# A change to a kernel

A Trainium2 kernel in raw Bass. Each change is traced through the code before it is run; then its result is given, and at the end why.

## The inputs

From the reference program:

~~~python
kernel_name = 'mk_flamingo_gated_d4_seqx_r8_02ba48'
~~~

The reference program's inputs, by name, type and shape:

~~~text
x: float32 [16, 64, 256]
ctx_2048: float32 [16, 64, 256]
itok_BxS_0_1023: int32 [16, 64]
mask_BxS2_bk0: bool [16, 64]
g_xattn: float32 [4]
g_ffn: float32 [4]
L0_xattn_Wq: float32 [512, 64]
L0_xattn_Wkv: float32 [1024, 64]
L0_xattn_Wout: float32 [64, 512]
L0_xattn_bout: float32 [64]
L0_ffn_W_up: float32 [16, 448, 256]
L0_ffn_W_gate: float32 [16, 448, 256]
L0_ffn_W_down: float32 [16, 256, 448]
L0_ffn_gate_inp: float32 [16, 256]
L1_xattn_W_kvc: float32 [256, 64]
L1_xattn_W_dq: float32 [256, 96]
L1_xattn_W_uq: float32 [96, 2048]
L1_xattn_W_qr: float32 [96, 1024]
L1_xattn_W_uk: float32 [64, 2048]
L1_xattn_W_kr: float32 [64, 64]
L1_xattn_W_uv: float32 [64, 2048]
L1_xattn_W_o: float32 [2048, 256]
L1_ffn_gate_w: float32 [32, 256]
L1_ffn_gate_b: float32 [32]
L1_ffn_w_gate: float32 [32, 256, 128]
L1_ffn_b_gate: float32 [32, 128]
L1_ffn_w_up: float32 [32, 256, 128]
L1_ffn_b_up: float32 [32, 128]
L1_ffn_w_down: float32 [32, 128, 256]
L1_ffn_b_down: float32 [32, 256]
L2_ffn_classifier_w: float32 [12, 256]
L2_ffn_e_score_correction_bias: float32 [12]
L2_ffn_gate_w: float32 [8, 128, 256]
L2_ffn_up_w: float32 [8, 128, 256]
L2_ffn_down_w: float32 [8, 256, 128]
L3_xattn_ln_w: float32 [256]
L3_xattn_ln_b: float32 [256]
L3_xattn_wq: float32 [2048, 256]
L3_xattn_wq_scale: float32 []
L3_xattn_q_in_scale: float32 [256]
L3_xattn_wqx: float32 [2048, 256]
L3_xattn_wqx_scale: float32 []
L3_xattn_qx_in_scale: float32 [256]
L3_xattn_wk: float32 [1024, 256]
L3_xattn_wk_scale: float32 []
L3_xattn_k_in_scale: float32 [256]
L3_xattn_wv: float32 [1024, 256]
L3_xattn_wv_scale: float32 []
L3_xattn_v_in_scale: float32 [256]
L3_xattn_w_kv_x: float32 [2048, 256]
L3_xattn_qln_w: float32 [128]
L3_xattn_qln_b: float32 [128]
L3_xattn_kln_w: float32 [128]
L3_xattn_kln_b: float32 [128]
L3_xattn_qxln_w: float32 [128]
L3_xattn_qxln_b: float32 [128]
L3_xattn_kxln_w: float32 [128]
L3_xattn_kxln_b: float32 [128]
L3_xattn_wproj: float32 [256, 4096]
L3_xattn_proj_w_scale: float32 []
L3_xattn_proj_in_scale: float32 []
L3_xattn_proj_smooth: float32 [4096]
L3_ffn_w_gate: float32 [256, 1024]
L3_ffn_w_up: float32 [256, 1024]
L3_ffn_w_down: float32 [1024, 256]
~~~

## The kernel

This version passes the check below. Parts that the changes do not touch are left out, as marked.

~~~python
from contextlib import ExitStack
import concourse.bass as bass
from concourse import mybir
F32 = mybir.dt.float32
BF16 = mybir.dt.bfloat16
I32 = mybir.dt.int32
U32 = mybir.dt.uint32
U8 = mybir.dt.uint8
U16 = mybir.dt.uint16
ALU = mybir.AluOpType
ACT = mybir.ActivationFunctionType
X = mybir.AxisListType.X
P = 128
TOKENS, D = 1024, 256
TILES = TOKENS // P
S = 64
BATCHES = TOKENS // S
EPS = 1e-5
BANK = 512
def repeat(ap, axis, n):
    wide = ap.unsqueeze(axis)
    shape = list(wide.shape)
    shape[axis] = n
    return wide.to_broadcast(shape)
def r32(ap):
    return ap.bitcast(mybir.dt.float32r)
PRODUCTS = ((0, 0), (0, 1), (1, 0))
def tile_of(t, i):
    return t[:, bass.ts(i, 1), :].rearrange("p a n -> p (a n)")
class Steps:
    def __init__(self, eng, sem):
        self.eng, self.sem, self.n, self.turn = eng, sem, 0, 0
    def link(self, ins):
        ins.then_inc(self.sem, 1)
        self.n += 1
        self.eng.wait_ge(self.sem, self.turn + self.n)
    def loop(self, i, per_turn):
        self.turn, self.first, self.per_turn = i * per_turn, self.n, per_turn
    def end(self, turns):
        assert self.n == self.first + self.per_turn, (self.n - self.first)
        self.n, self.turn = self.first + turns * self.per_turn, 0
class Counter:
    def __init__(self, sem, base):
        self.sem, self.base = sem, base
class Kit:
    def __init__(self, nc, ctx, ins, out):
        self.nc, self.ctx, self.ins, self.out = nc, ctx, ins, out
        self.top, self.shared = 0, {}
        self.psum = ctx.enter_context(nc.psum_tensor("psum", [P, 8, BANK], F32))
    def sb(self, name, shape, dt=F32):
        return self.ctx.enter_context(self.nc.sbuf_tensor(name, shape, dt))
    def local(self, name, shape, dt=F32):
        size = 4 if dt in (F32, I32, U32) else 2 if dt == BF16 else 1
        for n in shape[1:]:
            size *= n
        t = self.nc.alloc_sbuf_tensor_at(name, shape, dt, offset=self.base + self.top)
        self.top += (size + 31) // 32 * 32
        assert self.base + self.top <= 229000, (name, self.base + self.top)
        return t
    def sem(self, name):
        return self.ctx.enter_context(self.nc.semaphore(name))
    def counter(self, name, total):
        if name not in self.shared:
            self.shared[name] = [self.sem(name), 0]
        sem, base = self.shared[name]
        self.shared[name][1] += total
        return Counter(sem, base)
    def bank(self, i, n=BANK):
        return self.psum[:, i, 0:n]
    def banks(self, i, k):
        return self.psum[:, i:i + k, :].rearrange("p k n -> p (k n)")
def norm_stage(k, feature_major, parts=None):
    stats_ready = k.counter("norm_stats_ready", 1)
    root_ready = k.counter("norm_root_ready", 1)
    rows_ready = k.counter("norm_rows_ready", TILES)
    turned = k.counter("norm_turned", TILES if feature_major else 0)
    copied = k.counter("norm_copied", TILES if feature_major and not parts else 0)
    PAIR = 2 * P
    x, xn, xnT, psum = k.x, k.xn, k.xnT, k.psum
    def vector(v, st):
        for t in range(TILES):
            ins = v.bn_stats(k.bn[:, t, :], x[:, t, :])
        st.link(ins)
        for t in range(TILES):
            ins = v.bn_aggr(k.mean_var[:, t, :], k.bn[:, t, :])
        st.link(ins)
        v.tensor_scalar(k.var[:, :], k.mean_var[:, :, 1], EPS, None, ALU.add).then_inc(stats_ready.sem, 1)
        v.wait_ge(root_ready.sem, root_ready.base + 1)
        for t in range(TILES):
            v.tensor_scalar(xn[:, t, :], x[:, t, :], k.mean_var[:, t, 0:1], k.rstd[:, t:t + 1],
                            ALU.subtract, ALU.mult).then_inc(rows_ready.sem, 1)
        v.wait_ge(rows_ready.sem, rows_ready.base + TILES)
        if parts:
            both, high, low = parts
            for m in range(TILES // 2):
                c = slice(m * PAIR, (m + 1) * PAIR)
                v.wait_ge(high.sem, high.base + m + 1)
                v.tensor_tensor(r32(both[:, 1, :, c]), psum[:, m, :].rearrange("p (h n) -> p h n", h=2), both[:, 0, :, c],
                                ALU.subtract).then_inc(low.sem, 1)
        elif feature_major:
            v.wait_ge(copied.sem, copied.base + TILES)
    def gpsimd(g):
        g.wait_ge(stats_ready.sem, stats_ready.base + 1)
        g.tensor_tensor(k.rstd[:, :], k.var[:, :], k.minus_half[:, :], ALU.pow).then_inc(root_ready.sem, 1)
    def scalar(a):
        if parts:
            both, high, low = parts
            for m in range(TILES // 2):
                a.wait_ge(turned.sem, turned.base + 2 * m + 2)
                a.copy(r32(both[:, 0, :, m * PAIR:(m + 1) * PAIR]), psum[:, m, :].rearrange("p (h n) -> p h n", h=2)
                       ).then_inc(high.sem, 1)
        elif feature_major:
            for t in range(TILES):
                a.wait_ge(turned.sem, turned.base + t + 1)
                a.copy(xnT[:, :, t * P:(t + 1) * P], psum[:, t % 2, 0:2 * P].rearrange("p (h n) -> p h n", h=2)
                       ).then_inc(copied.sem, 1)
            a.wait_ge(copied.sem, copied.base + TILES)
    def tensor(pe):
        pe.wait_ge(rows_ready.sem, rows_ready.base + (1 if feature_major else TILES))
        if parts:
            for t in range(TILES):
                pe.wait_ge(rows_ready.sem, rows_ready.base + t + 1)
                for h in range(2):
                    at = h * PAIR + (t % 2) * P
                    ins = pe.transpose(psum[:, t // 2, at:at + P], xn[:, t, h * P:(h + 1) * P], k.ident[:, :])
                ins.then_inc(turned.sem, 1)
        elif feature_major:
            for t in range(TILES):
                pe.wait_ge(rows_ready.sem, rows_ready.base + t + 1)
                if t >= 2:
                    pe.wait_ge(copied.sem, copied.base + t - 1)
                for h in range(2):
                    ins = pe.transpose(psum[:, t % 2, h * P:(h + 1) * P], xn[:, t, h * P:(h + 1) * P], k.ident[:, :])
                ins.then_inc(turned.sem, 1)
            pe.wait_ge(copied.sem, copied.base + TILES)
    return dict(vector=vector, gpsimd=gpsimd, scalar=scalar, tensor=tensor)
def l0_attention(k):
    nc, psum, ins, gate = k.nc, k.psum, k.ins, k.gate
    HEADS, HD = 8, 64
    UNITS = 4 * HEADS
    TURNS, DEPTH = TILES // 2, 8
    k.top = 0
    wq = k.local("l0_wq", [HD, HEADS, P])
    wk = k.local("l0_wk", [HD, HEADS, HD])
# ... lines 145 to 152 stand in the diff
    t_sb = k.local("l0_t", [P, 2, 2, 4, 256])
    u_sb = k.local("l0_u", [P, 2, 2, HEADS, HD + 1])
    probs = k.local("l0_probs", [P, 2, 2, 256])
    probs_t = k.local("l0_probs_t", [P, 2, 2, 256])
    nmax = k.local("l0_nmax", [P, 2, 2])
    rsum = k.local("l0_rsum", [P, 2, 4])
    scaled = k.local("l0_scaled", [P, 2, HEADS, HD])
    out_t = k.local("l0_out_t", [P, 2, 2, P])
    upd = k.local("l0_upd", [P, 256])
    w_in, ctx_in = k.sem("l0_w_in"), [k.sem("l0_ctx_in0"), k.sem("l0_ctx_in1")]
# ... lines 163 to 168 stand in the diff
    pv_done, half_read = k.sem("l0_pv_done"), k.sem("l0_half_read")
    out_ready, out_turned, x_added = k.sem("l0_out_ready"), k.sem("l0_out_turned"), k.sem("l0_x_added")
    def head(i, g, lag=0):
        return not isinstance(i, int) or 0 <= UNITS * i + g - lag < TURNS * UNITS
    def later(i, g, n):
        return not isinstance(i, int) or UNITS * i + g >= n
    def next_batch(i, g):
        n = g // HEADS + 1
        return n if not isinstance(i, int) or 4 * i + n < 4 * TURNS else None
    def all_stages(eng, stage, loop=lambda i: None, end=lambda: None):
        for g in range(DEPTH):
            stage(0, g)
        with eng.Fori(0, TURNS - 1) as i:
            loop(i)
            for g in range(DEPTH, DEPTH + UNITS):
                stage(i, g)
            end()
        for g in range(DEPTH, DEPTH + UNITS):
            stage(TURNS - 1, g)
    def sync(sp):
        for dst, name in ((wq, "l0_wq"), (wk, "l0_wk"), (wv, "l0_wv"), (wo, "l0_wo"), (bout, "l0_bout")):
            sp.dma_start(dst[:], ins[name]).then_inc(w_in, 16)
        def load_ctx(t, s):
            for b in range(2):
                src = ins["ctx"][bass.ts(t * 2 + b, 1)].rearrange("a s d -> (a s) d")
                for half in range(2):
                    sp.dma_start(ctx2[64 * half:64 * half + 64, s, b, :], src).then_inc(ctx_in[s], 16)
        for s in range(2):
            load_ctx(s, s)
        with sp.Fori(0, TILES // 2 - 1) as i:
            for s in range(2):
                sp.wait_ge(x_added, 2 * i + s + 2)
                load_ctx(2 * i + 2 + s, s)
    def gpsimd(g):
        g.memset(a_pad[:], 0.0).then_inc(zeroed, 1)
        g.memset(u_sb[:], 1.0).then_inc(zeroed, 1)
# ... lines 205 to 210 stand in the diff
            g.tensor_tensor(r32(ctx_parts[:, s, 1]), ctx2[:, s, :, :], ctx_parts[:, s, 0], ALU.subtract
                            ).then_inc(ctx_split, 1)
        split(0, 0, 0)
        split(1, 1, 0)
        with g.Fori(0, TILES // 2 - 1) as i:
            split(2 * i + 2, 0, i + 1)
            split(2 * i + 3, 1, i + 1)
    def tensor(pe):
        pe.wait_ge(w_in, 5 * 16)
        for h in range(HEADS):
            c = slice(h * HD, (h + 1) * HD)
# ... lines 222 to 253 stand in the diff
            for it in range(2):
                for m, (tp, cp) in enumerate(PRODUCTS):
                    last = pe.matmul(psum[:, g % 2, 256 * it:256 * it + 256],
                                     r32(t_sb[r, n % 2, tp, h // 2, it * P:(it + 1) * P]), r32(ctx_parts[r, s, cp, b, :]),
                                     start=(m == 0), stop=(m == 2))
            last.then_inc(sim_ready, 1)
        def turn(i, g):
            pe.wait_ge(probs_ready, UNITS * i + g + 1)
            if later(i, g, 2):
                pe.wait_ge(turn_copied, UNITS * i + g - 1)
            for jt in range(2):
                for it in range(2):
                    last = pe.transpose(psum[:, 2 + g % 2, 256 * jt + it * P:256 * jt + (it + 1) * P],
                                        probs[:, g % 2, it, jt * P:(jt + 1) * P], k.ident[:, :])
            last.then_inc(turned, 1)
        def pv(i, g):
            n, h = divmod(g, HEADS)
            pe.wait_ge(turn_copied, UNITS * i + g + 1)
            if h == 0:
                pe.wait_ge(u_copied, 4 * i + n + 1)
            if h % 4 == 0 and later(i, g, 1):
                pe.wait_ge(half_read, 8 * i + g // 4)
            for it in range(2):
                for jt in range(2):
                    last = pe.matmul(psum[:, 4 + it, 65 * (h % 4):65 * (h % 4) + 65],
                                     probs_t[:, g % 2, jt, it * P:(it + 1) * P], u_sb[:, n % 2, jt, h, :],
                                     start=(jt == 0), stop=(jt == 1))
            last.then_inc(pv_done, 1)
        def turn_out(i, s, made):
            pe.wait_ge(out_ready, 2 * i + s + 1)
            pe.wait_ge(u_copied, made)
            for it in range(2):
                last = pe.transpose(psum[:, 6, it * P:(it + 1) * P], out_t[:, s, it, :], k.ident[:, :])
            last.then_inc(out_turned, 1)
        def stage(i, g):
            if head(i, g):
                sim(i, g)
            if head(i, g, 1):
                turn(i, g - 1)
            if head(i, g, 2):
                pv(i, g - 2)
            n = next_batch(i, g)
            if g % HEADS == 2 and n is not None:
                t_of(i, n)
            if g % HEADS == 4 and n is not None:
                u_of(i, n)
            if g in (22, 38):
                turn_out(i, g // 38, 4 * i + (g // HEADS + 2 if n is not None else 4))
        t_of(0, 0)
        u_of(0, 0)
        all_stages(pe, stage)
    def vector(v, st):
        v.sem_inc(x_added, 1)
        def normalise(i, half):
            n, hf = divmod(half, 2)
            v.wait_ge(pv_done, UNITS * i + 4 * half + 4)
            pair = psum[:, 4:6, 0:260].rearrange("p k (h o) -> p k h o", h=4)
            st.link(v.reciprocal(rsum[:, :, :], pair[:, :, :, HD]))
            for it in range(2):
                last = v.tensor_tensor(scaled[:, it, 4 * hf:4 * hf + 4, :], pair[:, it, :, 0:HD],
                                       repeat(rsum[:, it, :], 2, HD), ALU.mult)
            last.then_inc(half_read, 1)
            if hf == 1:
                v.wait_ge(half_read, 8 * i + half + 1)
                s, b = n // 2 % 2, n % 2
                for it in range(2):
                    last = v.tensor_reduce(out_t[:, s, it, b * HD:(b + 1) * HD],
                                           scaled[:, it, :, :].rearrange("p h o -> p o h"), X, ALU.add)
                if b == 1:
                    last.then_inc(out_ready, 1)
        def add(i, s):
            v.wait_ge(out_turned, 2 * i + s + 1)
            st.link(v.tensor_scalar(upd[:, :], psum[:, 6, 0:256], bout[:, 0:1], gate, ALU.add, ALU.mult))
            xt = tile_of(k.x, 2 * i + s)
            v.tensor_tensor(xt, xt, upd[:, :], ALU.add).then_inc(x_added, 1)
            v.wait_ge(x_added, 2 * i + s + 2)
        def t_low(i, n):
            v.wait_ge(t_high, 4 * i + n + 1)
            v.tensor_tensor(r32(t_sb[:, n % 2, 1, :, :].rearrange("p a n -> p (a n)")), k.banks(6, 2),
                            t_sb[:, n % 2, 0, :, :].rearrange("p a n -> p (a n)"), ALU.subtract).then_inc(t_copied, 1)
        def stage(i, g):
            if head(i, g):
                v.wait_ge(sim_ready, UNITS * i + g + 1)
                if later(i, g, 2):
                    v.wait_ge(probs_ready, UNITS * i + g - 1)
                v.tensor_reduce(nmax[:, g % 2, :], psum[:, g % 2, :].rearrange("p (t j) -> p t j", t=2), X,
                                ALU.max, negate=True).then_inc(nmax_ready, 1)
            if head(i, g, 1):
                v.wait_ge(turned, UNITS * i + g)
                if later(i, g, 3):
                    v.wait_ge(pv_done, UNITS * i + g - 2)
                v.tensor_copy(probs_t[:, (g - 1) % 2, :, :].rearrange("p a n -> p (a n)"),
                              k.bank(2 + (g - 1) % 2)).then_inc(turn_copied, 1)
            if head(i, g, 2) and (g - 2) % 4 == 3:
                normalise(i, (g - 2) // 4)
            n = next_batch(i, g)
            if g % HEADS == 3 and n is not None:
# ... lines 351 to 364 stand in the diff
            a.copy(r32(t_sb[:, n % 2, 0, :, :].rearrange("p a n -> p (a n)")), k.banks(6, 2)).then_inc(t_high, 1)
        def u_copy(i, n):
            a.wait_ge(u_done, 4 * i + n + 1)
            for jt in range(2):
                last = a.copy(u_sb[:, n % 2, jt, :, 0:HD], psum[:, 6 + jt, :].rearrange("p (h o) -> p h o", h=HEADS))
            last.then_inc(u_copied, 1)
        def stage(i, g):
            if head(i, g):
                a.wait_ge(nmax_ready, UNITS * i + g + 1)
                if later(i, g, 2):
                    a.wait_ge(turned, UNITS * i + g - 1)
                for it in range(2):
                    last = a.activation(probs[:, g % 2, it, :], psum[:, g % 2, 256 * it:256 * it + 256], ACT.Exp,
                                        bias=nmax[:, g % 2, it:it + 1])
                last.then_inc(probs_ready, 1)
            n = next_batch(i, g)
            if g % HEADS == 2 and n is not None:
                t_copy(i, n)
            if g % HEADS == 4 and n is not None:
                u_copy(i, n)
        t_copy(0, 0)
        u_copy(0, 0)
        all_stages(a, stage)
    return dict(sync=sync, gpsimd=gpsimd, tensor=tensor, vector=vector, scalar=scalar)
def top_mask(v, st, k, scores, E, top, buf):
    for t in range(TILES):
        ins = v.max(buf["top8"][:, t, :], scores[:, t, :])
    st.link(ins)
    for t in range(TILES):
        ins = v.max_index(buf["place"][:, t, :], buf["top8"][:, t, :], scores[:, t, :])
    st.link(ins)
    st.link(v.tensor_copy(buf["place_f"][:, :, :], buf["place"][:, :, :]))
    mask, hit = buf["mask"], buf["hit"]
    for j in range(top):
        st.link(v.tensor_tensor(mask[:, :, :] if j == 0 else hit[:, :, :], repeat(k.iota[:, 0:E], 1, TILES),
                                repeat(buf["place_f"][:, :, j], 2, E), ALU.is_equal))
        if j:
            st.link(v.tensor_tensor(mask[:, :, :], mask[:, :, :], hit[:, :, :], ALU.add))
def routed_ffn(k, name, E, H, HT, top, kind):
    nc, psum, ins, gate = k.nc, k.psum, k.ins, k.gate
    LOGITS = {"l0": E, "l1": E, "l2": 12}[kind]
    NU = HT * 2
    k.top = 0
    w_gu = k.local(name + "_w_gu", [P, 2, 2, 2, HT * H])
    w_dn = k.local(name + "_w_dn", [H, 2, HT, D])
    w_gu2 = k.local(name + "_w_gu2", [P, 2, 2, 2, 2, HT * H])
    w_dn2 = k.local(name + "_w_dn2", [H, 2, 2, HT, D])
    xnT2 = k.local(name + "_xnT2", [P, 2, 2, TOKENS])
    hid2 = k.local(name + "_hid2", [H, 2, 2, HT, TOKENS])
    hid = k.local(name + "_hid", [H, 2, 512])
    act_sb = k.local(name + "_act", [H, 2, 512])
    gate_w = k.local(name + "_gate_w", [P, 2, P])
    gate_w2 = k.local(name + "_gate_w2", [P, 2, 2, P])
    logits_t = k.local(name + "_logits_t", [P, TOKENS])
    logits = k.local(name + "_logits", [P, TILES, LOGITS])
    shifted = k.local(name + "_shifted", [P, TILES, LOGITS])
    buf = dict(top8=k.local(name + "_top8", [P, TILES, 8]), place=k.local(name + "_place", [P, TILES, 8], U32),
               place_f=k.local(name + "_place_f", [P, TILES, 8]), mask=k.local(name + "_mask", [P, TILES, LOGITS]),
               hit=k.local(name + "_hit", [P, TILES, LOGITS]))
    total = k.local(name + "_total", [P, TILES])
    w_all = k.local(name + "_w_all", [P, LOGITS, TILES])
    w_cur = k.local(name + "_w_cur", [P, 2, TILES])
    w_cur_a = k.local(name + "_w_cur_a", [P, 2, TILES])
    weighted = k.local(name + "_weighted", [P, 2, TILES // 2, D])
    if kind == "l1":
        gate_b = k.local(name + "_gate_b", [P, E])
        bias = k.local(name + "_bias", [H, E, 2])
        bias_cur = k.local(name + "_bias_cur", [H, 2, 2])
        b_down = k.local(name + "_b_down", [E, D])
        w_turned = k.local(name + "_w_turned", [E, TOKENS])
        glu_in = k.local(name + "_glu_in", [H, 2, 512])
        glu = k.local(name + "_glu", [H, 512])
        up_sb = k.local(name + "_up", [H, 2, 512])
    if kind == "l2":
        score_b = k.local(name + "_score_b", [P, LOGITS])
        biased = k.local(name + "_biased", [P, TILES, LOGITS])
        passed = k.local(name + "_passed", [P, TILES, D])
    n_small = {"l0": 1, "l1": 4, "l2": 2}[kind]
    small_in = k.counter("ffn_small_in", 16 * n_small)
    w_in = [k.counter(f"ffn_w_in{s}", 16 * (E // 2)) for s in range(2)]
# ... lines 445 to 455 left out
    xn_high, xn_low = k.counter("ffn_xn_high", TILES // 2), k.counter("ffn_xn_low", TILES // 2)
# ... lines 457 to 467 left out
    def sync(sp):
        for dst, src in small:
            sp.dma_start(dst, src).then_inc(small_in.sem, 16)
# ... lines 471 to 488 left out
    def tensor(pe):
        pe.wait_ge(small_in.sem, small_in.base + 16 * n_small)
        pe.wait_ge(gate_low.sem, gate_low.base + 1)
        for n in range(2):
            pe.wait_ge(xn_low.sem, xn_low.base + 2 * n + 2)
            for m, (xp, wp, h) in enumerate((a, b, h) for h in range(2) for a, b in PRODUCTS):
                last = pe.matmul(psum[:, 4 + n, :], r32(gate_w2[:, wp, h, :]), r32(xnT2[:, xp, h, n * 512:n * 512 + 512]),
# ... lines 496 to 502 left out
        def gate_up(e, s):
            pe.wait_ge(gu_low.sem, gu_low.base + e + 1)
            for u in range(NU):
                ht, nh = divmod(u, 2)
                if not (isinstance(e, int) and NU * e + u < 2):
                    pe.wait_ge(banks_read.sem, banks_read.base + NU * e + u - 1)
                for g in range(2):
                    for m, (wp, xp, h) in enumerate((a, b, h) for h in range(2) for a, b in PRODUCTS):
                        last = pe.matmul(psum[0:H, 2 * (u % 2) + g, :], r32(w_gu2[:, s, wp, h, g, ht * H:(ht + 1) * H]),
                                         r32(xnT2[:, xp, h, nh * 512:nh * 512 + 512]), start=(m == 0), stop=(m == 5))
                last.then_inc(gu_ready.sem, 1)
        def down(e, s):
            pe.wait_ge(w_dn_low.sem, w_dn_low.base + e + 1)
            pe.wait_ge(hid_low.sem, hid_low.base + NU * e + NU)
            for pair in range(4):
# ... lines 518 to 521 left out
                for half in range(2):
                    t = 2 * pair + half
                    for m, (hp, wp, ht) in enumerate((a, b, ht) for ht in range(HT) for a, b in PRODUCTS):
                        last = pe.matmul(psum[:, 4 + pair, D * half:D * half + D],
                                         r32(hid2[:, s, hp, ht, t * P:(t + 1) * P]), r32(w_dn2[:, s, wp, ht, :]),
# ... lines 527 to 549 left out
    def vector(v, st):
        v.sem_inc(dn_ready.sem, 4)
        def token_weights():
# ... lines 553 to 562 left out
            if kind == "l2":
                st.link(v.tensor_reduce(total[:, :], logits[:, :, :], X, ALU.max))
                v.tensor_tensor(shifted[:, :, :], logits[:, :, :], repeat(total[:, :], 2, LOGITS), ALU.subtract
# ... lines 566 to 577 left out
                st.link(v.tensor_tensor(passed[:, :, :], k.xn[:, :, :], repeat(total[:, :], 2, D), ALU.mult))
                st.link(v.tensor_tensor(k.x[:, :, :], k.x[:, :, :], passed[:, :, :], ALU.add))
            else:
                top_mask(v, st, k, logits, LOGITS, top, buf)
                v.tensor_tensor(shifted[:, :, :], logits[:, :, :], repeat(buf["top8"][:, :, 0], 2, LOGITS), ALU.subtract
# ... lines 583 to 596 left out
        def hidden(e, s):
            if kind == "l1":
                st.link(v.tensor_copy(bias_cur[:, s, :], bias[:, bass.ts(e, 1), :].rearrange("p a b -> p (a b)")))
            for u in range(NU):
                ht, nh = divmod(u, 2)
                dst = hid[:, u % 2, :]
                if not (isinstance(e, int) and NU * e + u < 2):
                    v.wait_ge(hid_low.sem, hid_low.base + NU * e + u - 1)
                g_bank, u_bank = psum[0:H, 2 * (u % 2), :], psum[0:H, 2 * (u % 2) + 1, :]
                if kind == "l1":
# ... lines 607 to 613 left out
                    v.scalar_tensor_tensor(dst, up_sb[:, u, :], 8.0, glu[:, :], ALU.min, ALU.mult).then_inc(hid_ready.sem, 1)
                    v.wait_ge(hid_ready.sem, hid_ready.base + NU * e + u + 1)
                else:
                    v.wait_ge(act_ready.sem, act_ready.base + NU * e + u + 1)
                    v.tensor_tensor(dst, act_sb[:, u % 2, :], u_bank, ALU.mult).then_inc(hid_ready.sem, 1)
# ... lines 619 to 651 left out
    def run(eng, prepare_gate_up, prepare_down, unit, add, after_first=lambda: None):
        def expert(e, s, turn):
            for u in range(NU):
                if u == (NU // 2 if HT > 1 else 0) and not (isinstance(e, int) and e == E - 1):
# ... lines 656 to 669 left out
    def scalar(a):
        def prepare_gate_up(e, s, turn):
            a.wait_ge(w_in[s].sem, w_in[s].base + 16 * (turn + 1))
            if not (isinstance(e, int) and e < 2):
                a.wait_ge(gu_ready.sem, gu_ready.base + NU * (e - 1))
            a.copy(r32(w_gu2[:, s, 0]), w_gu[:, s]).then_inc(gu_high.sem, 1)
        def prepare_down(e, s, turn):
            a.wait_ge(w_dn_in[s].sem, w_dn_in[s].base + 16 * (turn + 1))
            if not (isinstance(e, int) and e == 0):
                a.wait_ge(dn_ready.sem, dn_ready.base + 4 * e)
            a.copy(r32(w_dn2[:, s, 0]), w_dn[:, s]).then_inc(w_dn_high.sem, 1)
        def unit(e, s, u):
# ... lines 682 to 685 left out
            else:
                a.wait_ge(gu_ready.sem, gu_ready.base + NU * e + u + 1)
                if not (isinstance(e, int) and NU * e + u < 2):
# ... lines 689 to 691 left out
            a.copy(r32(hid2[:, s, 0, ht, nh * 512:nh * 512 + 512]), hid[:, u % 2, :]).then_inc(hid_high.sem, 1)
        def add(e, s):
            a.copy(w_cur_a[:, s, :], w_all[:, bass.ts(e, 1), :].rearrange("p a t -> p (a t)")).then_inc(w_cur_a_ready.sem, 1)
# ... lines 695 to 704 left out
        a.copy(r32(gate_w2[:, 0]), gate_w[:, :, :]).then_inc(gate_high.sem, 1)
        prepare_gate_up(0, 0, 0)
        for n in range(2):
            a.wait_ge(logits_t_ready.sem, logits_t_ready.base + n + 1)
            a.copy(logits_t[:, n * 512:n * 512 + 512], psum[:, 4 + n, :]).then_inc(logits_t_copied.sem, 1)
# ... lines 710 to 717 left out
    def gpsimd(g):
        def prepare_gate_up(e, s, turn):
            g.wait_ge(gu_high.sem, gu_high.base + e + 1)
            g.tensor_tensor(r32(w_gu2[:, s, 1]), w_gu[:, s], w_gu2[:, s, 0], ALU.subtract).then_inc(gu_low.sem, 1)
        def prepare_down(e, s, turn):
            g.wait_ge(w_dn_high.sem, w_dn_high.base + e + 1)
            g.tensor_tensor(r32(w_dn2[:, s, 1]), w_dn[:, s], w_dn2[:, s, 0], ALU.subtract).then_inc(w_dn_low.sem, 1)
        def unit(e, s, u):
            ht, nh = divmod(u, 2)
            c = slice(nh * 512, nh * 512 + 512)
            g.wait_ge(hid_high.sem, hid_high.base + NU * e + u + 1)
            g.tensor_tensor(r32(hid2[:, s, 1, ht, c]), hid[:, u % 2, :], hid2[:, s, 0, ht, c], ALU.subtract
# ... lines 730 to 735 left out
        g.tensor_tensor(r32(gate_w2[:, 1]), gate_w[:, :, :], gate_w2[:, 0], ALU.subtract).then_inc(gate_low.sem, 1)
        prepare_gate_up(0, 0, 0)
        run(g, prepare_gate_up, prepare_down, unit, add)
    return dict(sync=sync, gpsimd=gpsimd, tensor=tensor, vector=vector, scalar=scalar, parts=(xnT2, xn_high, xn_low))
# ... lines 740 to 745 left out
def l2_attention(k):
    psum, ins, gate = k.psum, k.ins, k.gate
# ... lines 748 to 763 left out
    def tensor(pe):
        for b in range(BATCHES):
            t, r, c = b // 2, slice(64 * (b % 2), 64 * (b % 2) + 64), slice(b * S, (b + 1) * S)
# ... lines 767 to 776 left out
        for b in range(BATCHES):
            t, r = b // 2, slice(64 * (b % 2), 64 * (b % 2) + 64)
# ... lines 779 to 781 left out
    def vector(v, st):
# ... lines 783 to 785 left out
        st.link(v.tensor_scalar(off[:, :, :], mask[:, :, :], 1.0, -NEG, ALU.subtract, ALU.mult))
# ... lines 787 to 791 left out
        v.tensor_tensor(probs[:, :, :], probs[:, :, :], repeat(stat[:, :], 2, S), ALU.subtract
# ... lines 793 to 801 left out
    def scalar(a):
# ... lines 803 to 805 left out
        a.copy(probs_t[:, :], psum[0:S, 3:5, :].rearrange("p a n -> p (a n)")).then_inc(turn_copied, 1)
    return dict(sync=sync, tensor=tensor, vector=vector, scalar=scalar)
def l1_attention(k):
    psum, ins, gate = k.psum, k.ins, k.gate
# ... lines 810 to 855 left out
    def sync(sp):
        for dst, name in loads:
            sp.dma_start(dst, ins[name]).then_inc(loaded, 16)
    def tensor(pe):
# ... lines 860 to 875 left out
        for b in range(BATCHES):
            for half in (slice(0, S), slice(S, P)):
# ... lines 878 to 893 left out
        for h in range(H):
            r = slice(64 * (h // 2 % 2), 64 * (h // 2 % 2) + 64)
# ... lines 896 to 900 left out
        def queries(t, s, hf):
            pe.wait_ge(cur_ready, t + 1)
            if not (isinstance(t, int) and t == 0 and hf == 0):
# ... lines 904 to 911 left out
        def scores(t, s):
            pe.wait_ge(q_abs_copied, 2 * t + 2)
            pe.wait_ge(q_roped, 2 * t + 2)
            for b in range(2):
                for hp in range(HP):
                    last = pe.matmul(psum[:, 4 + b, hp * S:(hp + 1) * S],
                                     q[:, s, b, 2 * hp:2 * hp + 2, :].rearrange("p h n -> p (h n)"),
# ... lines 919 to 934 left out
        def project_out(t, s):
            pe.wait_ge(av_copied, 2 * t + 2)
            for hp in range(HP):
                last = pe.matmul(psum[:, 6, 0:D], o_cat[:, hp, :, :].rearrange("p b n -> p (b n)"), b2[:, hp, :],
                                 start=(hp == 0), stop=(hp == HP - 1))
# ... lines 940 to 957 left out
    def gpsimd(g):
# ... lines 959 to 962 left out
        def stage(t, s):
            if not (isinstance(t, int) and t < 2):
# ... lines 965 to 974 left out
    def vector(v, st):
# ... lines 976 to 980 left out
        st.link(v.tensor_tensor(off[:, :, :], repeat(k.iota64[:, :], 1, BATCHES), repeat(seg[:, :], 2, S), ALU.subtract))
        st.link(v.tensor_scalar(good[:, :, :], off[:, :, :], 0.0, None, ALU.is_le))
        st.link(v.scalar_tensor_tensor(good[:, :, :], off[:, :, :], -8.0, good[:, :, :], ALU.is_ge, ALU.mult))
        st.link(v.tensor_scalar(off[:, :, :], good[:, :, :], 1.0, -NEG, ALU.subtract, ALU.mult))
        def roped(dst, plain_banks, swapped_banks):
# ... lines 986 to 991 left out
            return v.tensor_tensor(dst, rope_a[L:P, :] if len(dst.shape) == 2 else
                                   rope_a[L:P, :].rearrange("p (h b n) -> p h b n", b=2, n=S),
                                   rope_b[L:P, :] if len(dst.shape) == 2 else
# ... lines 995 to 1001 left out
        def shift(t, s):
            for b in range(2):
# ... lines 1004 to 1010 left out
                v.tensor_tensor(p, p, repeat(stat[:, b, :], 2, S), ALU.subtract).then_inc(shifted_ready, 1)
# ... lines 1012 to 1018 left out
        def add(t, s):
            v.wait_ge(out_ready, t + 1)
            xt = tile_of(k.x, t)
# ... lines 1022 to 1040 left out
    def scalar(a):
        a.wait_ge(s_kv, 1)
        a.copy(kcat[0:L, :], psum[0:L, 0:2, :].rearrange("p a n -> p (a n)")).then_inc(s_kv_c, 1)
        a.wait_ge(s_qc, 1)
        a.copy(qc[:, :], psum[0:QC, 2:4, :].rearrange("p a n -> p (a n)")).then_inc(s_qc_c, 1)
        a.wait_ge(s_a, 1)
        a.copy(aq[:, :, 0:L], psum[0:QC, 4:6, :].rearrange("p a (h n) -> p (a h) n", n=L)).then_inc(s_a_c, 1)
        a.wait_ge(s_kv, 2)
        for half in (slice(0, S), slice(S, P)):
            last = a.copy(kv_diag[half, :, half], psum[half, 6:8, :].rearrange("p a (b n) -> p (a b) n", n=L))
        last.then_inc(s_kv_c, 1)
        a.wait_ge(s_b, 1)
        a.copy(b2[:, :, :].rearrange("p h n -> p (h n)"), k.banks(4, 4)).then_inc(s_b_c, 1)
        a.preload_act_table(ACT.Exp)
        def queries(t, s, hf):
            a.wait_ge(q_ready, 2 * t + hf + 1)
            for b in range(2):
                src = psum[0:L, 0:2, :].rearrange("p a (h b n) -> p (a h) b n", b=2, n=S)
                last = a.copy(q[0:L, s, b, 8 * hf:8 * hf + 8, :], src[:, :, b, :])
# ... lines 1060 to 1064 left out
        def copies(t, s):
            for b in range(2):
                a.wait_ge(turned, 2 * t + b + 1)
                a.copy(probs_t[:, b, :], psum[:, 6 + b, :]).then_inc(turn_copied, 1)
        def head_outputs(t, s):
            for b in range(2):
                a.wait_ge(av_ready, 2 * t + b + 1)
                a.copy(o_cat[:, :, b, :], psum[:, 4 + b, :].rearrange("p (h n) -> p h n", n=S)).then_inc(av_copied, 1)
# ... lines 1073 to 1093 left out
def l3_attention(k):
    psum, ins, gate = k.psum, k.ins, k.gate
# ... lines 1096 to 1120 left out
    ctx2 = k.local("l3a_ctx2", [P, 2, 2, TOKENS])
# ... lines 1122 to 1151 left out
    def sync(sp):
        for dst, src in small:
            sp.dma_start(dst, src).then_inc(loaded, 16)
        def load(g, s):
            for dst, name in ((raw, "l3a_raw"), (raw_v, "l3a_raw_v"), (w_out, "l3a_w_out"), (smooth, "l3a_smooth")):
                names = " ".join("abc"[:len(dst.shape) - 2])
                sp.dma_start(dst[:, s].rearrange(f"p {names} -> p ({names})"), ins[name][bass.ts(g, 1)].rearrange("e p n -> p (e n)")).then_inc(w_in[s], 16)
# ... lines 1159 to 1174 left out
    def known(i):
        return isinstance(i, int)
# ... lines 1177 to 1195 left out
    def tensor(pe):
        for t in range(TILES):
# ... lines 1198 to 1200 left out
            for h in range(2):
                last = pe.transpose(psum[:, t % 2, h * P:(h + 1) * P], k.xn[:, t, h * P:(h + 1) * P], k.ident[:, :])
# ... lines 1203 to 1218 left out
        def project(i, n):
# ... lines 1220 to 1227 left out
            c = slice(t * P, (t + 1) * P)
            for bank, cols, lhs, w in ((0, slice(0, 256), 0, w_q), (0, slice(256, 512), 1, w_q),
                                       (1, slice(0, 128), 2, w_k), (1, slice(128, 256), 3, w_k),
                                       (1, slice(256, 512), None, w_k)):
                if lhs is None:
                    pairs = [(ctx2[:, a, h, c], w[:, s, b, h, cols]) for h in range(2) for a, b in PRODUCTS]
                else:
                    pairs = [(xq[:, lhs, h, c], w[:, s, b, h, cols]) for h in range(2) for b in range(2)]
                for m, (lhsT, rhs) in enumerate(pairs):
                    last = pe.matmul(psum[:, bank, cols], r32(lhsT), r32(rhs), start=(m == 0), stop=(m == len(pairs) - 1))
# ... lines 1238 to 1270 left out
        def project_out(i, n):
# ... lines 1272 to 1276 left out
            for j in range(4):
                for part in range(2):
                    last = pe.matmul(psum[:, 7, 0:D], r32(cat_q[:, n % 2, j, :]), r32(w_out2[:, n // TILES % 2, part, j, :]),
# ... lines 1280 to 1292 left out
    def gpsimd(g_):
# ... lines 1294 to 1296 left out
        def out_weights(i, g):
            g_.wait_ge(out_high, 2 * i + g + 1)
            g_.tensor_tensor(r32(w_out2[:, g % 2, 1]), w_out[:, g % 2], w_out2[:, g % 2, 0], ALU.subtract
# ... lines 1300 to 1313 left out
        def quantised_heads(i, n):
# ... lines 1315 to 1317 left out
            g_.tensor_tensor(r32(cat_q[:, n % 2, :, :].rearrange("p j n -> p (j n)")), shifted[:, n % 2, :],
                             power[:, n % 2, :], ALU.subtract).then_inc(cat_ready, 1)
# ... lines 1320 to 1327 left out
        def quantised_inputs(m):
            se, h, c = XQ_BLOCKS[m]
            g_.wait_ge(xq_shifted, m + 1)
            g_.tensor_tensor(r32(xq[:, se, h, c:c + 512]), shifted[:, m % 2, :], power[:, m % 2, :], ALU.subtract
# ... lines 1332 to 1335 left out
    def vector(v, st):
        for t in range(TILES):
            last = v.bn_stats(k.bn[:, t, :], k.xn[:, t, :])
# ... lines 1339 to 1344 left out
        for t in range(TILES):
            last = v.tensor_scalar(k.xn[:, t, :], k.xn[:, t, :], k.mean_var[:, t, 0:1], k.rstd[:, t:t + 1],
                                   ALU.subtract, ALU.mult)
# ... lines 1348 to 1355 left out
        v.tensor_tensor(r32(ctx2[:, 1]), k.ctxT[:, :, :], ctx2[:, 0], ALU.subtract).then_inc(ctx_ready, 1)
# ... lines 1357 to 1362 left out
        def shift(i, n):
# ... lines 1364 to 1369 left out
            v.tensor_tensor(four(probs, n), src, repeat(stat[:, n % 2, :], 2, S), ALU.subtract).then_inc(shift_ready, 1)
# ... lines 1371 to 1389 left out
        def low_weights(i, g, j):
            s, (dst, col, scale) = g % 2, CHUNKS[j]
            v.wait_ge(w_high, 6 * (2 * i + g) + j + 1)
            if scale is None:
                last = v.tensor_tensor(r32(dst[:, s, 1, :, col:col + P]), psum[:, 5, 256:512].rearrange("p (h n) -> p h n", h=2),
                                       dst[:, s, 0, :, col:col + P], ALU.subtract)
            else:
                for h in range(2):
                    last = v.scalar_tensor_tensor(r32(dst[:, s, 1, h, col:col + P]), psum[:, 5, 256 + h * P:256 + (h + 1) * P],
                                                  w_scale[:, h, scale:scale + 1], dst[:, s, 0, h, col:col + P],
                                                  ALU.mult, ALU.subtract)
            last.then_inc(w_low, 1)
        def value_weights(i, g):
# ... lines 1403 to 1406 left out
            for h in range(2):
                v.tensor_scalar(r32(w_k[:, s, 0, h, P:2 * P]), raw_v[:, s, 0, h, :], w_scale[:, h, 3:4], None, ALU.mult)
            st.link(v.tensor_copy(r32(w_k[:, s, 0, :, 3 * P:4 * P]), raw_v[:, s, 1, :, :]))
            for h in range(2):
                v.scalar_tensor_tensor(r32(w_k[:, s, 1, h, P:2 * P]), raw_v[:, s, 0, h, :], w_scale[:, h, 3:4],
                                       w_k[:, s, 0, h, P:2 * P], ALU.mult, ALU.subtract)
            v.tensor_tensor(r32(w_k[:, s, 1, :, 3 * P:4 * P]), raw_v[:, s, 1, :, :],
                            w_k[:, s, 0, :, 3 * P:4 * P], ALU.subtract).then_inc(wv_ready, 1)
# ... lines 1415 to 1447 left out
    def scalar(a):
        a.copy(r32(ctx2[:, 0]), k.ctxT[:, :, :]).then_inc(ctx_ready, 1)
# ... lines 1450 to 1459 left out
        def high_weights(i, g, j):
            s, (dst, col, scale) = g % 2, CHUNKS[j]
# ... lines 1462 to 1464 left out
            if scale is None:
                last = a.copy(r32(dst[:, s, 0, :, col:col + P]), psum[:, 5, 256:512].rearrange("p (h n) -> p h n", h=2))
            else:
                for h in range(2):
                    last = a.mul(r32(dst[:, s, 0, h, col:col + P]), psum[:, 5, 256 + h * P:256 + (h + 1) * P],
                                 w_scale[:, h, scale:scale + 1])
            last.then_inc(w_high, 1)
        def out_weights(i, g):
# ... lines 1473 to 1475 left out
            a.copy(r32(w_out2[:, g % 2, 0]), w_out[:, g % 2]).then_inc(out_high, 1)
        def squared(i, n):
# ... lines 1478 to 1483 left out
            a.copy(proj[:, n % 2, 0:4, :], psum[:, 0, :].rearrange("p (j d) -> p j d", j=4))
            a.copy(values[:, n % VALUE_SLOTS, :, :], pairs[:, :, 1, :])
            a.copy(proj[:, n % 2, 4:6, :], pairs[:, :, 0, :]).then_inc(proj_read, 1)
# ... lines 1487 to 1506 left out
        def probs_copy(i, n):
# ... lines 1508 to 1510 left out
            for b in range(2):
                rows = slice(b * S, (b + 1) * S)
                last = a.copy(probs_t[rows, n % 2, :, :, b, :],
                              psum[rows, 5, 0:256].rearrange("p (t h n) -> p t h n", t=2, h=2))
# ... lines 1515 to 1529 left out
def l3_ffn(k):
    psum, ins, gate = k.psum, k.ins, k.gate
# ... lines 1532 to 1577 left out
    def vector(v, st):
        for n in range(UNITS):
# ... lines 1580 to 1593 left out
            v.tensor_tensor(rank[:, 2, :], near[:, 2, :], skip[:, 0, :], ALU.subtract)
            st.link(v.tensor_tensor(rank[:, 3, :], near[:, 2, :], skip[:, 1, :], ALU.add))
            v.tensor_tensor(rank[:, 0, :], rank[:, 0, :], far[:, :], ALU.add)
            v.tensor_tensor(rank[:, 1, :], rank[:, 1, :], near[:, 0, :], ALU.subtract)
            v.tensor_tensor(rank[:, 2, :], rank[:, 2, :], near[:, 1, :], ALU.subtract)
# ... lines 1599 to 1656 left out
def build(nc, ins, out, which=range(8)):
    with ExitStack() as ctx:
        k = Kit(nc, ctx, ins, out)
        k.x = k.sb("x", [P, TILES, D])
        k.xn = k.sb("xn", [P, TILES, D])
# ... lines 1662 to 1669 left out
        k.base = (nc.sbuf_base + 31) // 32 * 32
# ... lines 1671 to 1674 left out
        for n, (name, make, gate, feature_major) in enumerate(stage_list(k, which)):
            k.gate = k.gates[:, gate:gate + 1]
            stage = make(k)
            stages.append((norm_stage(k, feature_major, stage.get("parts")), stage))
        k.stages = len(stages)
        last = end_stage(k)
        block = ctx.enter_context(nc.Block())
        @block.sync
        def _(sp):
            first["sync"](sp)
            for n, (norm, stage) in enumerate(stages):
# ... lines 1686 to 1691 left out
        def _(g):
            first["gpsimd"](g)
            for n, (norm, stage) in enumerate(stages):
# ... lines 1695 to 1700 left out
        def _(pe):
            first["tensor"](pe)
            for n, (norm, stage) in enumerate(stages):
# ... lines 1704 to 1708 left out
        def _(v):
            st = Steps(v, dve_step)
            first["vector"](v, st)
            for n, (norm, stage) in enumerate(stages):
# ... lines 1713 to 1716 left out
        def _(a):
            first["scalar"](a)
            for n, (norm, stage) in enumerate(stages):
# ... lines 1720 to 1723 left out
def host_arrays(inputs):
# ... lines 1725 to 1741 left out
    def down(w, rows):
        return w.reshape(w.shape[0], -1, rows, D).transpose(0, 2, 1, 3).reshape(w.shape[0], rows, -1)
    def feature_halves(w):
        return w.reshape(2, P, -1).transpose(1, 0, 2)
    def widened(w):
        return np.concatenate([w, np.zeros((w.shape[0], P - w.shape[1]), w.dtype)], 1)
# ... lines 1748 to 1762 left out
    rows = np.repeat(mask.reshape(TILES, 2, S), S, axis=1).transpose(1, 0, 2)
    c["l2a_mask"] = np.ascontiguousarray(rows).view(np.int32).reshape(P, -1)
# ... lines 1765 to 1784 left out
    for n, name in enumerate(("wq_scale", "wqx_scale", "wk_scale", "wv_scale", "proj_w_scale", "proj_in_scale")):
        c[f"l3a_scalar{n}"] = a["L3_xattn_" + name].reshape(1)
    kx, vx = a["L3_xattn_w_kv_x"].reshape(2, 8, P, D)
    rows = [a["L3_xattn_wq"].reshape(8, 2, P, D), a["L3_xattn_wqx"].reshape(8, 2, P, D),
            a["L3_xattn_wk"].reshape(8, 1, P, D), kx[:, None]]
    c["l3a_raw"] = np.concatenate(rows, 1).transpose(0, 2, 1, 3).reshape(8, P, -1)
# ... lines 1791 to 1814 left out
~~~

## The check

Each version is built for the chip and then run in the instruction-level simulator with its race detector on. The run must end, and the outputs must be finite and agree with the reference within bounds. A version can fail by a data race, a semaphore race, a deadlock, NaN or inf, wrong values, a read of memory that it has not written, or a refusal by the build. The simulator fills memory that was never written with NaN and refuses most reads of bytes that still belong to an earlier tile.

## Change 1, to the kernel above

~~~diff
--- before.py
+++ after.py
@@ -145,8 +145,9 @@
     wv = k.local("l0_wv", [HD, HEADS, HD])
     wo = k.local("l0_wo", [HD, HEADS, HD])
     bout = k.local("l0_bout", [P, 1])
-    a_pad = k.local("l0_a_pad", [P, 2, HEADS * HD])
-    b_t = k.local("l0_b_t", [HD, HEADS * HD])
+    a_pad = k.local("l0_a_pad", [P, 2, 2, HEADS * HD])
+    b_t = k.local("l0_b_t", [HD, 2, HEADS * HD])
+    xn_parts = k.local("l0_xn_parts", [P, 2, 2, 256])
     ctx2 = k.local("l0_ctx2", [P, 2, 2, 256])
     ctx_parts = k.local("l0_ctx_parts", [P, 2, 2, 2, 256])
     zeros = k.local("l0_zeros", [P, 2, 256])
@@ -163,6 +164,7 @@
     zeroed, folded, fold_copied = k.sem("l0_zeroed"), k.sem("l0_folded"), k.sem("l0_fold_copied")
     t_done, t_high, t_copied = k.sem("l0_t_done"), k.sem("l0_t_high"), k.sem("l0_t_copied")
     ctx_high, ctx_split = k.sem("l0_ctx_high"), k.sem("l0_ctx_split")
+    xn_high, xn_split = k.sem("l0_xn_high"), k.sem("l0_xn_split")
     u_done, u_copied = k.sem("l0_u_done"), k.sem("l0_u_copied")
     sim_ready, nmax_ready, probs_ready = k.sem("l0_sim_ready"), k.sem("l0_nmax_ready"), k.sem("l0_probs_ready")
     turned, turn_copied = k.sem("l0_turned"), k.sem("l0_turn_copied")
@@ -205,6 +207,12 @@
         g.memset(zeros[:], 0.0).then_inc(zeroed, 1)
         g.wait_ge(zeroed, 3)
         def split(t, s, turn):
+            if not (isinstance(t, int) and t < 2):
+                g.wait_ge(t_done, 2 * t - 2)
+            g.tensor_tensor(r32(xn_parts[:, s, 0, :]), tile_of(k.xn, t), zeros[:, 0, :], ALU.add).then_inc(xn_high, 1)
+            g.wait_ge(xn_high, t + 1)
+            g.tensor_tensor(r32(xn_parts[:, s, 1, :]), tile_of(k.xn, t), xn_parts[:, s, 0, :], ALU.subtract
+                            ).then_inc(xn_split, 1)
             g.wait_ge(ctx_in[s], 64 * (turn + 1))
             g.tensor_tensor(r32(ctx_parts[:, s, 0]), ctx2[:, s, :, :], zeros[:, :, :], ALU.add).then_inc(ctx_high, 1)
             g.wait_ge(ctx_high, t + 1)
@@ -222,32 +230,35 @@
             pe.matmul(psum[:, 2, c], wq[:, h, :], wk[:, h, :], start=True, stop=True)
             last = pe.matmul(psum[0:HD, 3, c], wv[:, h, :], wo[:, h, :], start=True, stop=True)
         last.then_inc(folded, 1)
-        pe.wait_ge(fold_copied, 3)
+        pe.wait_ge(fold_copied, 6)
         def t_of(i, n):
             s, b = n // 2 % 2, n % 2
             if later(i, n * HEADS, 1):
                 pe.wait_ge(u_copied, 4 * i + n)
             if b == 0 and later(i, n * HEADS, 1):
                 pe.wait_ge(x_added, 2 * i + n // 2)
+            if b == 0:
+                pe.wait_ge(xn_split, 2 * i + n // 2 + 1)
             for hp in range(4):
-                last = pe.matmul(psum[:, 6 + hp // 2, 256 * (hp % 2):256 * (hp % 2) + 256],
-                                 a_pad[:, b, hp * P:(hp + 1) * P], tile_of(k.xn, 2 * i + n // 2),
-                                 start=True, stop=True)
+                for m, (ap, xp) in enumerate(PRODUCTS):
+                    last = pe.matmul(psum[:, 6 + hp // 2, 256 * (hp % 2):256 * (hp % 2) + 256],
+                                     r32(a_pad[:, ap, b, hp * P:(hp + 1) * P]), r32(xn_parts[:, s, xp, :]),
+                                     start=(m == 0), stop=(m == 2))
             last.then_inc(t_done, 1)
         def u_of(i, n):
             s, b = n // 2 % 2, n % 2
-            pe.wait_ge(ctx_in[s], 64 * (i + n // 4 + 1))
+            pe.wait_ge(ctx_split, 2 * i + n // 2 + 1)
             pe.wait_ge(t_copied, 4 * i + n + 1)
             for jt in range(2):
-                last = pe.matmul(psum[:, 6 + jt, :], ctx2[0:HD, s, b, jt * P:(jt + 1) * P], b_t[:, :],
-                                 start=True, stop=True)
+                for m, (cp, bp) in enumerate(PRODUCTS):
+                    last = pe.matmul(psum[:, 6 + jt, :], r32(ctx_parts[0:HD, s, cp, b, jt * P:(jt + 1) * P]), r32(b_t[:, bp, :]),
+                                     start=(m == 0), stop=(m == 2))
             last.then_inc(u_done, 1)
         def sim(i, g):
             n, h = divmod(g, HEADS)
             s, b = n // 2 % 2, n % 2
             if h == 0:
                 pe.wait_ge(t_copied, 4 * i + n + 1)
-                pe.wait_ge(ctx_split, 2 * i + n // 2 + 1)
             if later(i, g, 2):
                 pe.wait_ge(probs_ready, UNITS * i + g - 1)
             r = slice(64 * (h % 2), 64 * (h % 2) + 64)
@@ -351,14 +362,18 @@
                 t_low(i, n)
             if g in (23, 39):
                 add(i, g // 39)
+        v.wait_ge(fold_copied, 3)
+        for rows, dst, bank in ((slice(0, 64), a_pad[0:64, :, 0, :], 2), (slice(64, 128), a_pad[64:128, :, 1, :], 2),
+                                (slice(0, 64), b_t[:, :, :], 3)):
+            v.tensor_tensor(r32(dst[:, 1, :]), psum[rows, bank, :], dst[:, 0, :], ALU.subtract).then_inc(fold_copied, 1)
         t_low(0, 0)
         all_stages(v, stage, lambda i: st.loop(i, 8 + 2), lambda: st.end(TURNS - 1))
     def scalar(a):
         a.wait_ge(zeroed, 3)
         a.wait_ge(folded, 1)
-        a.copy(a_pad[0:64, 0, :], psum[0:64, 2, :]).then_inc(fold_copied, 1)
-        a.copy(a_pad[64:128, 1, :], psum[64:128, 2, :]).then_inc(fold_copied, 1)
-        a.copy(b_t[:, :], psum[0:64, 3, :]).then_inc(fold_copied, 1)
+        a.copy(r32(a_pad[0:64, 0, 0, :]), psum[0:64, 2, :]).then_inc(fold_copied, 1)
+        a.copy(r32(a_pad[64:128, 0, 1, :]), psum[64:128, 2, :]).then_inc(fold_copied, 1)
+        a.copy(r32(b_t[:, 0, :]), psum[0:64, 3, :]).then_inc(fold_copied, 1)
         a.preload_act_table(ACT.Exp)
         def t_copy(i, n):
             a.wait_ge(t_done, 4 * i + n + 1)
~~~

### Trace

1. The diff in order.
- Locals: `a_pad` becomes [P,2,2,512], `b_t` becomes [64,2,512], and `xn_parts` [P,2,2,256] is new.
- Semaphores: `xn_high` and `xn_split` are new.
- `split` (GpSimd): two `tensor_tensor` instructions read `tile_of(k.xn, t)` and fill `xn_parts[:, s, 0/1]`, with a `t_done` wait from t = 2 on.
- `tensor`: `fold_copied` is awaited at 6. `t_of` does three products into banks 6 and 7 from `a_pad` and `xn_parts`. `u_of` does three products from `ctx_parts` and `b_t`, and waits on `ctx_split` in place of `ctx_in`. `sim` loses its `ctx_split` wait.
- `vector`: three subtractions from banks 2 and 3 produce the low parts, each raising `fold_copied`.
- `scalar`: three copies now write the high parts through `r32`.

2. Space. The growth is 4096 + 2048 + 4096 = 10240 bytes per partition. The printed locals of this stage are:
- wq 4096, wk, wv and wo 6144, bout 32
- a_pad 8192, b_t 4096, xn_parts 4096
- ctx2 4096, ctx_parts 8192, zeros 2048
- t_sb 16384, u_sb 8320, probs and probs_t 8192, small ones 64
- scaled 4096, out_t 2048, upd 1024

The sum is 81120. The base is not printed in full, but the routed stages put far larger locals on the same base: `xnT2` alone is 16384, and `hid2` is 16384 times HT. No shortage shows.

3. Who makes the low halves of `a_pad`? Scalar waits for `zeroed` at 3 and `folded` at 1, then its three copies take `fold_copied` to 3. Vector waits for 3 and adds 4, 5 and 6, and PE waits for 6. Until Vector has passed its wait, only Scalar's increments exist, so 3 has one meaning. Six means all six writes are done.

The shapes: `a_pad[0:64, :, 0, :]` is [64,2,512], so `dst[:, 1, :]` is [64,512], matching `psum[0:64, 2, :]`. The second row starts at partition 64 on every operand, and each instruction has one PSUM input and one SBUF input, which the Trainium skill's PSUM page allows. For b = 0, rows 64 to 127 of both parts stay at zero from `g.memset(a_pad[:], 0.0)`. That memset precedes the Vector writes through `zeroed`, Scalar and `fold_copied`. This count and this layout hold.

4. Do banks 2 and 3 collide while Vector reads them? Scalar's reads end before count 3, and PE next writes them in `turn`, after its wait for 6. Vector is therefore alone there.

5. The memset writes `a_pad` as plain F32, while PE reads it as `r32`. Zero has the same bits in either form, so the value is right. Whether the build demands an r32 writer is something the Trainium skill does not say. That stays as a small build risk.

6. Reuse of `xn_parts`. `split(t)` waits `t_done >= 2*t - 2`, and `t_done` rises once per batch.
- t = 2: the wait is 2, which is batches 0 and 1, the readers of tile 0 in slot 0.
- t = 3: the wait is 4, batches 2 and 3, slot 1.
- t = 7 (i = 2): the wait is 12, batches 0 to 11, so tile 5 has been read.

In the loop, t = 2*i + 2 gives 4*i + 2, the same formula. The slot reuse is guarded exactly.

7. Reader side. `t_of(i, n)` with b = 0 waits `xn_split >= 2*i + n//2 + 1`. (0,0) waits 1, (0,2) waits 2 in slot 1, (0,4) waits 3 in slot 0. For b = 1 the same tile was already awaited.

A cycle is possible only if tile t needed its own products first. Tile 2 needs `t_done` 2, which batches 0 and 1 give after `xn_split` 1. No cycle forms. Inside `split`, the low part waits for `xn_high >= t + 1`, so the read after write on GpSimd has the semaphore that the GPSIMD page asks for.

8. `u_of` and the wait removed from `sim`. `u_of(i, n)` waits `ctx_split >= 2*i + n//2 + 1` and is issued at g % 8 == 4 of the preceding batch, before `sim` of batch n. `u_of(0, 0)` precedes all stages. PE itself has therefore already waited for the same value.

The dropped `ctx_in` wait belonged to a PE read of `ctx2` that is also gone. GpSimd still waits `ctx_in[s] >= 64 * (turn + 1)`. Overwriting `ctx2` needs `x_added`, which follows sims that followed `ctx_split`. Overwriting `ctx_parts` needs the reload, hence the same `x_added`, which comes after the `u_of` reads of that tile. This part closes.

9. The moved read: GpSimd now reads `k.xn`. Who writes it, and which wait covers that? The writer is Vector in `norm_stage`: after `v.wait_ge(root_ready.sem, root_ready.base + 1)`, eight `tensor_scalar` instructions write `xn[:, t, :]`, each raising `rows_ready`.

GpSimd's norm part waits for `stats_ready`, does the pow and raises `root_ready`. It does not wait on `rows_ready`. It thus releases Vector's writes and continues at once.

10. GpSimd from that point: memset `a_pad`, memset `u_sb`, memset `zeros`, then `g.wait_ge(zeroed, 3)`, which only its own memsets raise. Then `split(0, 0, 0)` runs. For t = 0 the guard `isinstance(t, int) and t < 2` skips the `t_done` wait, and the first instruction reads `tile_of(k.xn, 0)`. The `ctx_in` wait comes later, and is raised by DMAs that say nothing of Vector. `split(1, 1, 0)` likewise reads tile 1 without an edge from Vector. From t = 2 on, `t_done` does carry the order, since PE waited for `rows_ready` at TILES (or its feature-major waits).

11. Could something close it elsewhere? The build's body between norm and stage on GpSimd is left out, so a barrier there cannot be excluded. The printed norm gives PE and Vector explicit `rows_ready` waits and gives GpSimd none, which fits a GpSimd queue that had no business with `xn` before this stage. The old `split` touched only `ctx2`, `ctx_parts` and `zeros`.

12. What would be seen? Two memsets of 2048 and 2080 elements plus one of 512 likely outlast eight 256-element Vector instructions, so the values may well be right in simulated time. That is timing only. The semaphores leave Vector's write of `xn[:, 0, :]` and GpSimd's read unordered, and the race detector looks for exactly that.

13. Weighing. The fold chain, slot reuse, `ctx_split` order and shapes hold. The F32 memset under an r32 read is a lesser build risk. The leading fault is the unordered read of `k.xn` tiles 0 and 1 by GpSimd against Vector's normalisation writes. The forecast is a reported data race on `xn`.

Verdict before the run: it fails with a data race (chance of passing: 13 in 100).

### Result

The version failed with a data race.

~~~text
RaceCondition: Single-core race (core 0)
READ(xn) without proper synchronization with prior op WRITE(xn) which is DVE instruction #18, but this READ is only synchronized with DVE instructions through #17.
Prior Instruction I-7373 : DVE TensorScalarPtr wait:S[norm_root_ready]>=1 out=[dt.float32@xn_set:[[2048, 128], [1, 256]]] in=[dt.float32@x_set:[[2048, 128], [1, 256]], dt.float32@mean_var_set:[[16, 128], [1, 1]], dt.float32@rstd_set:[[8, 128], [1, 1]]] op0=AluOpType.subtract reverse0=False op1=AluOpType.mult reverse1=False apply_transpose=False is_tensor_scalar_addr=False is_scalar_tensor_tensor=False is_tensor_tensor_scan=False negate_second_output=False  update:S[norm_rows_ready]++1
Current Instruction I-555 :  PL TensorTensor wait:S[l0_zeroed]>=3 out=[dt.float32r@l0_xn_parts_56_set:[[1024, 128], [1, 256]]] in=[dt.float32@xn_set:[[2048, 128], [1, 256]], dt.float32@l0_zeros_59_set:[[512, 128], [1, 256]]] op=AluOpType.add  update:S[l0_xn_high]++1
~~~

## Trying a fix

Steps 9 and 10 found it: PL I-555 reads `xn` tile 0 synchronized only through DVE #17, the `stats_ready` instruction; DVE #18, I-7373, writes it. GpSimd needs `rows_ready` at TILES. Its norm part holds that counter and covers tiles 0 and 1 in one place.

~~~diff
--- before.py
+++ after.py
@@ -103,4 +103,5 @@
         g.wait_ge(stats_ready.sem, stats_ready.base + 1)
         g.tensor_tensor(k.rstd[:, :], k.var[:, :], k.minus_half[:, :], ALU.pow).then_inc(root_ready.sem, 1)
+        g.wait_ge(rows_ready.sem, rows_ready.base + TILES)
     def scalar(a):
         if parts:
~~~

The wait follows the `root_ready` increment, so Vector can always write its eight rows and no cycle forms. The next norm raises `rows_ready` only after GpSimd's next `root_ready`, so the count is safe in every stage. Space is unchanged. A second fault hidden by the race, in the three-product paths or left-out lines, remains possible, but the slot and fold counts were found to hold. Chance of passing: 88 in 100.

The patched version passed the check.

The run confirms that the wait closes the reported race and that no second fault shows in the check; the patched version was not run on a chip. The patch cures the fault but adds more order than needed. Every norm stage now holds GpSimd for all eight rows, feature-major ones too, and the three memsets lose their overlap with Vector's writes. A wait for all eight rows in `gpsimd` of `l0_attention`, before `split(0, 0, 0)`, would order the reads without holding the memsets or the other stages; that form was not run.

## Why change 1 failed

The deciding rule is in the Trainium skill's overview: engines run independently and order each other only by semaphores. Before the change `split` used only `ctx2`, `ctx_parts` and `zeros`, and PE, which read `xn`, waited for `rows_ready` at TILES. A chip is exposed as well. The three memsets may hide the hazard in time, but they guarantee nothing (not run).

The trace in hindsight. The forecast of a data race on `xn` was right. Steps 9 and 10 decided it, and they hold. The space terms of step 2 recount to 81120, and the `t_done` waits of 2, 4 and 12 in step 6 hold. Step 7 asks more than the page it cites: that page wants a wait where a different Q7 core wrote the partitions, and here each core reads only what it wrote itself; the wait's count is right. Step 11 left open a barrier in the unprinted body of `build`; the message shows that none orders this pair. The patched version also settles step 5's doubt about the F32 memset under an `r32` read as far as build and check go, and supports the closures of steps 3, 4 and 6 to 8. Step 12's timing is a guess that no run measures.

To carry over. When a change makes an engine read a shared buffer it did not read before, look for a wait on that engine which covers the writer's completion, directly or through another engine, as `t_done` does from t = 2 on. A handshake that only releases the writer, such as `root_ready` here, gives no order after its writes.
